# A change to a kernel

A Trainium2 kernel in raw Bass. Each change is traced through the code before it is run; then its result is given, and at the end why.

## The inputs

The reference program's inputs, by name, type and shape:

~~~text
x: float32 [4, 512, 512]
ctx_2048: float32 [4, 512, 512]
g_xattn: float32 [1]
g_ffn: float32 [1]
L0_ffn_gamma: float32 [512]
L0_ffn_beta: float32 [512]
L0_ffn_mu: float32 [512, 16, 128]
L0_ffn_scale: float32 [1]
L0_ffn_W1: float32 [16, 512, 128]
L0_ffn_b1: float32 [16, 128]
L0_ffn_W2: float32 [16, 128, 512]
L0_ffn_b2: float32 [16, 512]
~~~

## The kernel

This version passes the check below. Parts that the changes do not touch are left out, as marked.

~~~python
from contextlib import ExitStack
import concourse.bass as bass
from concourse import mybir
ALU = mybir.AluOpType
ACT = mybir.ActivationFunctionType
AX_X = mybir.AxisListType.X
F32 = mybir.dt.float32
F32R = mybir.dt.float32r
F16 = mybir.dt.float16
BF16 = mybir.dt.bfloat16
I32 = mybir.dt.int32
P = 128
# ... lines 13 to 15 left out
EXP_MASK = 0x7F800000
UNIT = 2.0 ** 13
LOGIT_ROOM = 60.0
def flamingo_block(nc, x, ctx_w, g_xattn, g_ffn, gamma, beta, mu, scale, w1, b1, w2, b2, out):
    B, N, D = x.shape
    _, E, S = mu.shape
    H = w1.shape[2]
    KD = D // P
    NT = N // P
    G = 4
    NG = E // G
    W = G * S
    assert S == P and H == P and N == 512 and D == 512 and W == 512 and NG == 4 and NT == 4 and KD == 4
    x_rows = x.rearrange("b n d -> (b n) d")
    ctx_rows = ctx_w.rearrange("b n d -> (b n) d")
# ... lines 31 to 35 left out
    with ExitStack() as es:
        def sb(name, shape, dt=F32):
            return es.enter_context(nc.sbuf_tensor(name, shape, dt))
        def sem(name):
            return es.enter_context(nc.semaphore(name))
        acc = [es.enter_context(nc.psum_tensor(f"acc{t}", [P, D], F32)) for t in range(NT)]
        ps_l = es.enter_context(nc.psum_tensor("ps_l", [P, N], F32))
        ps_zh = es.enter_context(nc.psum_tensor("ps_zh", [P, N], F32))
        ps_t = es.enter_context(nc.psum_tensor("ps_t", [P, N], F32))
        ps_y = es.enter_context(nc.psum_tensor("ps_y", [P, N], F32))
# ... lines 46 to 66 left out
        w1_max = sb("w1_max", [P, KD])
        w1_unit = sb("w1_unit", [P, 5])
# ... lines 69 to 71 left out
        work = sb("work", [P, 2, 2, D])
# ... lines 73 to 78 left out
        amax = sb("amax", [P, 2, 4])
        amax_all = sb("amax_all", [P, 2, 4])
        quant = sb("quant", [P, 2, 4])
# ... lines 82 to 95 left out
        def by_block(ap):
            return ap.rearrange("p (k c) -> p k c", c=P)
        with nc.sbuf_tensor("prod", [P, 2, D], F32) as prod:
            pass
        massT_hi = sb("massT_hi", [E, N], F32R)
        massT_lo = sb("massT_lo", [E, N], F32R)
        b2_raw, diag, ones = prod[0:E, 0, :], by_block(eT[:, 0, :]), hn[:, 0, :]
        with nc.sbuf_tensor("mu_raw", [P, KD, E * S], F32) as mu_raw, nc.sbuf_tensor("w1_raw", [P, KD, E * H], F32) as w1_raw:
# ... lines 104 to 108 left out
        eT_hi = sb("eT_hi", [P, G, N], F32R)
        eT_lo = sb("eT_lo", [P, G, N], F32R)
        h_hi = sb("h_hi", [P, G, H], F32R)
        h_lo = sb("h_lo", [P, G, H], F32R)
        z_hi = sb("z_hi", [P, N], F32R)
        z_lo = sb("z_lo", [P, N], F32R)
        last = sb("last", [P, NT, D])
        x1_dram = nc.dram_tensor("x1_dram", [B * N, D], F32, kind="Internal").ap()
        consts_in, b2_in, b1_in = sem("consts_in"), sem("b2_in"), sem("b1_in")
        mu_in = [sem(f"mu_in{i}") for i in range(KD)]
# ... lines 119 to 125 stand in the diff
        pool_const, ones_done = sem("pool_const"), sem("ones_done")
        tanh_done, dve_small, dve_w1 = sem("tanh_done"), sem("dve_small"), sem("dve_w1")
        mu_squared, mu_summed, mu_clamped, mu_rooted = sem("mu_squared"), sem("mu_summed"), sem("mu_clamped"), sem("mu_rooted")
        mu_added = sem("mu_added")
        mu_diag, mu_spread, mu_scaled, mu_hi_done, mu_lo_done = sem("mu_diag"), sem("mu_spread"), sem("mu_scaled"), sem("mu_hi_done"), sem("mu_lo_done")
        w1_all_max, w1_hi_done, w1_lo_done = sem("w1_all_max"), sem("w1_hi_done"), sem("w1_lo_done")
        w_amax_done, w_amax_all = sem("w_amax_done"), sem("w_amax_all")
        x_var_done, x_rstd_done = sem("x_var_done"), sem("x_rstd_done")
        q_scale_done, q_scaled, q_step_done = sem("q_scale_done"), sem("q_scaled"), sem("q_step_done")
        q_done, q_turned, q_copied = sem("q_done"), sem("q_turned"), sem("q_copied")
        prod_done, prod_scaled, prod_added = sem("prod_done"), sem("prod_scaled"), sem("prod_added")
        var1_done, rstd1_done, var2_done, rstd2_done = sem("var1_done"), sem("rstd1_done"), sem("var2_done"), sem("rstd2_done")
        ln_done, affine_done, squares_done, l2_done = sem("ln_done"), sem("affine_done"), sem("squares_done"), sem("l2_done")
        rl2_done, unit_done, unit_turned, uT_hi_done, uT_lo_done = (sem("rl2_done"), sem("unit_done"), sem("unit_turned"),
                                                                    sem("uT_hi_done"), sem("uT_lo_done"))
        dve_early, dve_link, pool_early, pool_link = sem("dve_early"), sem("dve_link"), sem("pool_early"), sem("pool_link")
        w2_half, w2_split, held = sem("w2_half"), sem("w2_split"), sem("held")
        l_done, y_done, h_done, z_done, t_done, f_done = (sem("l_done"), sem("y_done"), sem("h_done"), sem("z_done"),
                                                          sem("t_done"), sem("f_done"))
        exp_done, gelu_done, y_hi_done, z_hi_done, e_hi_done = (sem("exp_done"), sem("gelu_done"), sem("y_hi_done"),
                                                                sem("z_hi_done"), sem("e_hi_done"))
        rden_done, hn_done, hb_done, h_hi_done, h_lo_done = (sem("rden_done"), sem("hn_done"), sem("hb_done"),
                                                             sem("h_hi_done"), sem("h_lo_done"))
        y_lo_done, z_lo_done, eT_hi_done, eT_lo_done = sem("y_lo_done"), sem("z_lo_done"), sem("eT_hi_done"), sem("eT_lo_done")
        e_lo_done, e_sum_done = sem("e_lo_done"), sem("e_sum_done")
        mass_sum_done, mass_turned, mass_split, zr_done = (sem("mass_sum_done"), sem("mass_turned"), sem("mass_split"),
                                                            sem("zr_done"))
        sums_done, out_ready = sem("sums_done"), sem("out_ready")
        W1_LINKS, DVE_LINKS, POOL_LINKS = KD + 5, 72, 12
        EARLY_BANKS = (ps_y, ps_l, ps_zh, ps_t)
        FIRST_Q = 3 * NT
        class Chain:
            def __init__(self, engine, semaphore, start=0):
                self.engine, self.semaphore, self.start, self.count = engine, semaphore, start, 0
            def then(self, instruction):
                self.count += 1
                instruction.then_inc(self.semaphore, 1)
                self.engine.wait_ge(self.semaphore, self.start + self.count)
# ... lines 164 to 171 left out
        def nth_product(b, t, kb):
            return b * (NT * KD) + ((t // 2) * 2 * KD + 2 * kb + t % 2)
        def banks16(bank):
            return bank[:, 0:D // 2].bitcast(BF16)
        def u_view(u, par, t):
            return u[:, :].rearrange("p (a k n) -> p a k n", a=2, k=KD)[:, bass.ds(par, 1), :, t * P:(t + 1) * P].rearrange(
                "p a k n -> p (a k) n")
        mu_squares = [flat(eT[:, :, :])] + [flat(half_of[:, k:k + 2, :]).bitcast(F32) for half_of, k in ((mu_hi, 0), (mu_hi, 2), (mu_lo, 0))]
        def z_place(j, final):
# ... lines 181 to 186 stand in the diff
        @block.sync
        def _(sp):
# ... lines 189 to 195 stand in the diff
                sp.wait_ge(prod_added, nth_product(b, t, KD - 1) + 1)
                sp.dma_start(x1_dram[bass.ds(b * N + t * P, P), :], x1[:, t, :]).then_inc(x1_stored[t], 16)
            def load_b1(n, g):
                if n is not None:
                    sp.wait_ge(hb_done, n)
                sp.dma_start(b1_bc[:, :], b1_flat[bass.ds(g * W, W)].partition_broadcast(P)).then_inc(b1_in, 16)
            def load_w2(b, *experts):
                for e in experts:
                    sp.wait_ge(w2_split, b * E + e)
                    sp.dma_start(w2_raw[:, :], w2_dram[:, e % E, :]).then_inc(w2_in, 16)
            def outputs(b):
                for t in range(NT):
                    sp.wait_ge(out_written[t], (b + 1) * 16)
                    hold(sp)
                    sp.wait_ge(x1_stored[t], b * 16 + 16)
                    sp.dma_start(last[:, t, :], x1_dram[bass.ds(b * N + t * P, P), :]).then_inc(last_in[t], 16)
                for t in range(NT):
                    sp.wait_ge(out_ready, nth(b, t) + 1)
# ... lines 214 to 232 stand in the diff
            for t in range(NT):
                store_x1(0, t)
            sp.wait_ge(unit_turned, NT)
            for t in range(NT):
                load_ctx(1, t, 2 * NT + t, True)
                sp.wait_ge(x1_stored[t], 16)
                load_x(1, t)
            with sp.Fori(0, B - 1) as b:
# ... lines 241 to 252 left out
                sp.wait_ge(unit_turned, nth(b + 1, NT - 1) + 1)
# ... lines 254 to 257 left out
                for t in range(NT):
                    sp.wait_ge(x1_stored[t], b * 16 + 32)
# ... lines 260 to 271 left out
            for t in range(NT):
                sp.wait_ge(out_written[t], 16 * B + 16)
        @block.gpsimd
        def _(pool):
            def reduce_weights(b, t):
# ... lines 277 to 279 left out
                nc.gpsimd.partition_all_reduce(amax_all[:, w, :], amax[:, w, :], P, bass.bass_isa.ReduceOp.max).then_inc(w_amax_all, 1)
# ... lines 281 to 291 left out
            def l2(b, t):
                root(b, t, 3, squares_done, 4, half[:, :], l2_done)
            def round_(n, w, link, first=False):
# ... lines 295 to 299 left out
                nc.gpsimd.tensor_tensor(q16[:, w, :], a, m, ALU.subtract).then_inc(q_done, 1)
            def add(b, t, kb):
                pool.wait_ge(prod_scaled, nth_product(b, t, kb) + 1)
                nc.gpsimd.tensor_tensor(x1[:, t, :], x1[:, t, :], prod[:, t % 2, :], ALU.add).then_inc(prod_added, 1)
            def affine(b, t, link):
                y = y_of(b, t)
                pool.wait_ge(ln_done, nth(b, t) + 1)
                link.then(nc.gpsimd.tensor_tensor(y, y, gam[:, :], ALU.mult))
                nc.gpsimd.tensor_tensor(y, y, bet[:, :], ALU.add).then_inc(affine_done, 1)
            def split_w2(b, e):
                i, s = b * E + e, e % 2
                pool.wait_ge(w2_in, i * 16 + 16)
                pool.wait_ge(f_done, i + 1)
                hold(pool)
                nc.gpsimd.tensor_scalar(w2_hi[:, s, :], w2_raw[:, :], 1.0, 1.0, ALU.mult, ALU.mult).then_inc(w2_half, 1)
                pool.wait_ge(w2_half, i + 1)
                nc.gpsimd.tensor_tensor(w2_lo[:, s, :], w2_raw[:, :], w2_hi[:, s, :].bitcast(F32), ALU.subtract).then_inc(w2_split, 1)
# ... lines 317 to 325 left out
            def add_squares(k):
                pool.wait_ge(mu_squared, k + 1)
                total.then(nc.gpsimd.tensor_tensor(mu_squares[0], mu_squares[0], mu_squares[k], ALU.add))
# ... lines 329 to 337 left out
            for kb in (0, 1):
                for i in (0, 1):
                    add(0, i, kb)
            pool.wait_ge(mu_clamped, 1)
            nc.gpsimd.tensor_tensor(mu_norm[:, 1, :], mu_norm[:, 0, :], mhalf[:, :], ALU.pow).then_inc(mu_rooted, 1)
# ... lines 343 to 350 stand in the diff
            def low_mu(k):
                pool.wait_ge(mu_hi_done, k + 1)
                nc.gpsimd.tensor_tensor(mu_lo[:, k, :], mu_raw[:, k, :], mu_hi[:, k, :], ALU.subtract).then_inc(mu_lo_done, 1)
            both(rstd1, 0)
            both(lambda b, i: add(b, i, 0), 2)
            both(lambda b, i: add(b, i, 1), 2)
            both(rstd2, 0)
# ... lines 358 to 363 stand in the diff
            both(rstd2, 2)
            low_mu(1)
            both(lambda b, i: affine(b, i, link), 2)
            low_mu(2)
            both(l2, 2)
# ... lines 369 to 371 left out
            def batch(b, aside):
                link = Chain(pool, pool_link, b * POOL_LINKS)
                n_x, n_w = b * (2 * NT) + FIRST_Q, b * (2 * NT) + (FIRST_Q + NT)
                if not aside:
                    for e in range(E):
                        split_w2(b, e)
                    return
                x_rstd(b + 1, 0)
                split_w2(b, 0)
                x_rstd(b + 1, 1)
                split_w2(b, 1)
# ... lines 383 to 398 left out
                split_w2(b, 6)
# ... lines 400 to 404 left out
                split_w2(b, 7)
# ... lines 406 to 411 left out
                split_w2(b, 8)
                affine(b + 1, 0, link)
                add(b + 1, 3, 2)
                add(b + 1, 2, 3)
# ... lines 416 to 428 stand in the diff
                split_w2(b, 10)
                split_w2(b, 11)
                reduce_weights(b + 2, 0)
                reduce_weights(b + 2, 1)
                split_w2(b, 12)
                round_(n_w, 0, link)
                round_(n_w + 1, 1, link)
                split_w2(b, 13)
                reduce_weights(b + 2, 2)
                reduce_weights(b + 2, 3)
                split_w2(b, 14)
                round_(n_w + 2, 0, link)
                round_(n_w + 3, 1, link)
                split_w2(b, 15)
                assert link.count == POOL_LINKS, link.count
            with pool.Fori(0, B - 1) as b:
                batch(b, True)
            batch(B - 1, False)
        @block.scalar
# ... lines 448 to 457 stand in the diff
                nc.scalar.activation(wT[:, :, t * P:(t + 1) * P], by_block(banks16(bank)), ACT.Copy).then_inc(q_copied, 1)
            def keep_x(n, t, bank):
                act.wait_ge(q_turned, n + 1)
                nc.scalar.activation(qT[:, t, :, :], by_block(banks16(bank)), ACT.Copy).then_inc(q_copied, 1)
            def squares(b, t):
                act.wait_ge(affine_done, nth(b, t) + 1)
                w = t % 2
                scratch = eT[:, t, :] if isinstance(b, int) else work[:, w, 1, :]
                nc.scalar.activation(scratch, y_of(b, t), ACT.Square, accum_out=norm[:, w, 3:4]).then_inc(squares_done, 1)
            def unit(b, t):
                act.wait_ge(rl2_done, nth(b, t) + 1)
                nc.scalar.activation(y_of(b, t), y_of(b, t), ACT.Copy, scale=norm[:, t % 2, 5:6]).then_inc(unit_done, 1)
            def keep_u(b, t, par, bank):
                act.wait_ge(unit_turned, nth(b, t) + 1)
                hold(act)
                nc.scalar.activation(u_view(uT_hi, par, t), by_block(bank[:, :]), ACT.Copy).then_inc(uT_hi_done, 1)
# ... lines 474 to 480 left out
            def split_y(i, j, par):
                act.wait_ge(y_done, i + j + 1)
                hold(act)
                nc.scalar.activation(y_hi[:, j, :], ps_y[:, :], ACT.Copy, scale=y_scale[:, bass.ds(par * NT + j, 1)]).then_inc(y_hi_done, 1)
            def split_e(i, j):
                act.wait_ge(t_done, i + j + 1)
                nc.scalar.activation(e_hi[:, j, :, :], ps_t[:, :].rearrange("p (t s) -> p t s", s=S), ACT.Copy).then_inc(e_hi_done, 1)
            def split_z(i, j, final):
                bank, hi, _ = z_place(j, final)
                act.wait_ge(z_done, i + j + 1)
                nc.scalar.activation(hi, bank[:, :], ACT.Copy).then_inc(z_hi_done, 1)
# ... lines 492 to 512 left out
            def batch(b, follows):
                n_x, n_w = b * (2 * NT) + FIRST_Q, b * (2 * NT) + (FIRST_Q + NT)
                this, after = b % 2, (b + 1) % 2
                def aside(g, at):
# ... lines 517 to 539 left out
                    elif at == (2, "y0"):
                        unit(b + 1, 1)
                    elif at == (2, "e0"):
                        keep_u(b + 1, 0, after, ps_y)
                    elif at == (2, "z1"):
                        keep_u(b + 1, 1, after, ps_t)
                    elif at == (2, "e1"):
                        squares(b + 1, 2)
                    elif at == (2, "x2"):
                        squares(b + 1, 3)
                    elif at == (2, "z2"):
                        unit(b + 1, 2)
# ... lines 552 to 559 stand in the diff
                    elif at == (3, "y1"):
                        keep_w(n_w, 0, ps_l)
                    elif at == (3, "e1"):
                        scale_blocks(n_w + 2, 0)
                        scale_blocks(n_w + 3, 1)
                        keep_w(n_w + 1, 1, ps_y)
                    elif at == (3, "e2"):
                        keep_w(n_w + 2, 2, ps_y)
                    elif at == (3, "e3"):
                        keep_w(n_w + 3, 3, ps_l)
                for g in range(NG):
                    group(b, g, follows or g < NG - 1, after if g == NG - 1 else this, aside)
# ... lines 572 to 574 left out
            for k in range(KD):
# ... lines 576 to 580 left out
                keep(n + 1, n % NT + 1, ps_y)
# ... lines 582 to 584 left out
            def high_w1(k):
                act.wait_ge(w1_in[k], 16)
                if k == 0:
                    act.wait_ge(dve_w1, W1_LINKS)
                nc.scalar.activation(w1_hi[:, k, :], w1_raw[:, k, :], ACT.Copy, scale=w1_unit[:, 3:4]).then_inc(w1_hi_done, 1)
            def high_mu(k):
                act.wait_ge(mu_scaled, k + 1)
                nc.scalar.activation(mu_hi[:, k, :], mu_raw[:, k, :], ACT.Copy).then_inc(mu_hi_done, 1)
# ... lines 593 to 623 stand in the diff
                batch(b, True)
            batch(B - 1, False)
        @block.vector
        def _(dve):
            def statistics(src, w, link, done):
                link.then(nc.vector.bn_stats(stat[:, w, 0:6], src))
                hold(dve)
                link.then(nc.vector.bn_aggr(stat[:, w, 6:8], stat[:, w, 0:6]))
                nc.vector.tensor_scalar(stat[:, w, 7:8], stat[:, w, 7:8], LN_EPS, None, ALU.add).then_inc(done, 1)
            def standardise(dst, src, w, col, waits, n):
# ... lines 634 to 641 stand in the diff
                dve.wait_ge(w_amax_all, nth(b, t) + 1)
                link.then(nc.vector.tensor_scalar(w_dequant[:, :, t], amax_all[:, w, :], W_EPS, 1.0 / FP8_MAX, ALU.max, ALU.mult))
                nc.vector.reciprocal(quant[:, w, :], w_dequant[:, :, t]).then_inc(q_scale_done, 1)
            def x_stats(b, t, link):
                dve.wait_ge(x_in[t], b * 16 + 16)
                statistics(x1[:, t, :], t % 2, link, x_var_done)
            def x_scale(b, t, n, link, first=False):
                w = t % 2
                a = work[:, w, 0, :]
                dve.wait_ge(q_done, n - 1)
                link.then(standardise(a, x1[:, t, :], w, 0, x_rstd_done, nth(b, t)))
                link.then(nc.vector.tensor_reduce(amax[:, w, :], by_block(a), AX_X, ALU.max, apply_absolute_value=True))
                link.then(nc.vector.tensor_scalar(x_dequant[:, t, :], amax[:, w, :], ACT_EPS, 1.0 / FP8_MAX, ALU.max, ALU.mult))
                link.then(nc.vector.reciprocal(quant[:, w, :], x_dequant[:, t, :]))
                nc.vector.tensor_scalar(x_dequant[:, t, :], x_dequant[:, t, :], tgx[:, :], None, ALU.mult).then_inc(q_scale_done, 1)
            def step(n, w, link):
                a, m = work[:, w, 0, :], work[:, w, 1, :]
                dve.wait_ge(q_scaled, n + 1)
                link.then(nc.vector.tensor_scalar(m.bitcast(I32), a.bitcast(I32), EXP_MASK, None, ALU.bitwise_and))
                nc.vector.tensor_scalar(m, m, 2.0 ** -6, 1.5 * 2.0 ** 20, ALU.max, ALU.mult).then_inc(q_step_done, 1)
            def early_round(n, w, link):
# ... lines 663 to 667 left out
                nc.vector.tensor_tensor(q16[:, w, :], a, m, ALU.subtract).then_inc(q_done, 1)
            def dequants(t, link):
                link.then(nc.vector.tensor_tensor(dequant[:, t % 2, :, :], spread(x_dequant[:, t, :], NT), w_dequant[:, :, :], ALU.mult))
            def scale_product(b, t, kb, bank, first=False):
# ... lines 672 to 675 left out
                nc.vector.tensor_tensor(by_block(prod[:, w, :]), by_block(bank[:, :]), spread(dequant[:, w, kb, :]), ALU.mult).then_inc(prod_scaled, 1)
            def stats1(b, t, link):
                dve.wait_ge(prod_added, nth_product(b, t, KD - 1) + 1)
                statistics(x1[:, t, :], t % 2, link, var1_done)
            def stats2(b, t, link):
                y = y_of(b, t)
                if t >= 2 and not isinstance(b, int):
                    dve.wait_ge(unit_turned, nth(b, t) - 1)
                link.then(standardise(y, x1[:, t, :], t % 2, 1, rstd1_done, nth(b, t)))
                statistics(y, t % 2, link, var2_done)
# ... lines 686 to 688 left out
            def rl2(b, t, par, link):
                w = t % 2
                dve.wait_ge(l2_done, nth(b, t) + 1)
                link.then(nc.vector.tensor_scalar(norm[:, w, 4:5], norm[:, w, 4:5], L2_EPS, None, ALU.max))
                link.then(nc.vector.tensor_scalar(y_scale[:, bass.ds(par * NT + t, 1)], norm[:, w, 4:5], w1_unit[:, 4:5], None, ALU.mult))
                link.then(nc.vector.reciprocal(norm[:, w, 5:6], norm[:, w, 4:5]))
                nc.vector.tensor_scalar(norm[:, w, 5:6], norm[:, w, 5:6], UNIT, None, ALU.mult).then_inc(rl2_done, 1)
            def split_u(b, t, par, bank):
                dve.wait_ge(uT_hi_done, nth(b, t) + 1)
                nc.vector.tensor_tensor(u_view(uT_lo, par, t), by_block(bank[:, :]), u_view(uT_hi, par, t), ALU.subtract).then_inc(uT_lo_done, 1)
            def split_y(i, j, par):
                dve.wait_ge(y_hi_done, i + j + 1)
                nc.vector.scalar_tensor_tensor(y_lo[:, j, :], ps_y[:, :], y_scale[:, bass.ds(par * NT + j, 1)], y_hi[:, j, :].bitcast(F32),
                                               ALU.mult, ALU.subtract).then_inc(y_lo_done, 1)
# ... lines 703 to 719 left out
            def group(b, g, follows, par, aside):
# ... lines 721 to 723 left out
                nc.vector.reciprocal(rden[:, :], den[:, :]).then_inc(rden_done, 1)
                dve.wait_ge(rden_done, n)
                dve.wait_ge(h_done, n)
                nc.vector.tensor_tensor(hn[:, :, :], by_block(ps_y[:, :]), spread(rden[:, :]), ALU.mult).then_inc(hn_done, 1)
                dve.wait_ge(hn_done, n)
                dve.wait_ge(b1_in, n * 16)
                nc.vector.tensor_tensor(hn[:, :, :], hn[:, :, :], by_block(b1_bc[:, :]), ALU.add).then_inc(hb_done, 1)
# ... lines 731 to 751 left out
            def batch(b, follows):
                n_x, n_w = b * (2 * NT) + FIRST_Q, b * (2 * NT) + (FIRST_Q + NT)
                this, after = b % 2, (b + 1) % 2
                link = Chain(dve, dve_link, b * DVE_LINKS)
                def aside(g, at):
# ... lines 757 to 804 left out
                    elif at == (1, "y1"):
                        scale_product(b + 1, 2, 0, ps_l)
                    elif at == (1, "e1"):
                        stats1(b + 1, 1, link)
                        scale_product(b + 1, 3, 0, ps_y)
                    elif at == (1, "z2"):
                        scale_product(b + 1, 2, 1, ps_t)
                        stats2(b + 1, 0, link)
                    elif at == (1, "y2"):
                        scale_product(b + 1, 3, 1, ps_l)
                    elif at == (1, "e2"):
                        scale_product(b + 1, 2, 2, ps_y)
                    elif at == (1, "e3"):
                        scale_product(b + 1, 3, 2, ps_l)
                        stats2(b + 1, 1, link)
                        layernorm(b + 1, 0)
                    elif at == (2, "n"):
                        scale_product(b + 1, 2, 3, ps_zh)
                    elif at == (2, "h"):
                        scale_product(b + 1, 3, 3, ps_t)
# ... lines 825 to 850 stand in the diff
                    elif at == (3, "n"):
                        w_scale(b + 2, 0, n_w, link)
                        w_scale(b + 2, 1, n_w + 1, link)
                    elif at == (3, "z0"):
                        step(n_w, 0, link)
                        step(n_w + 1, 1, link)
                    elif at == (3, "z1"):
                        w_amax(b + 2, 2)
                        w_amax(b + 2, 3)
                    elif at == (3, "y1"):
                        w_scale(b + 2, 2, n_w + 2, link)
                        w_scale(b + 2, 3, n_w + 3, link)
                    elif at == (3, "e1"):
                        step(n_w + 2, 0, link)
                        step(n_w + 3, 1, link)
                for g in range(NG):
                    if g == NG - 1:
                        dve.wait_ge(e_sum_done, b * E + E)
                        nc.vector.tensor_copy(mass_sum[:, :, :], mass[:, bass.ds(this * NT, NT), :]).then_inc(mass_sum_done, 1)
                        nc.vector.tensor_reduce(z_row[:, :], mass[:, bass.ds(this * NT, NT), :], AX_X, ALU.add).then_inc(zr_done, 1)
                        dve.wait_ge(zr_done, b * 3 + 1)
                        nc.vector.reciprocal(z_inv[:, :], z_row[:, :]).then_inc(zr_done, 1)
                        dve.wait_ge(zr_done, b * 3 + 2)
                        nc.vector.tensor_scalar(z_inv[:, :], z_inv[:, :], tgf[:, :], None, ALU.mult).then_inc(zr_done, 1)
# ... lines 875 to 878 left out
                else:
                    dve.wait_ge(f_done, B * E + 2)
# ... lines 881 to 885 left out
            def w1_largest(k):
                dve.wait_ge(w1_in[k], 16)
                w.then(nc.vector.tensor_reduce(w1_max[:, k:k + 1], w1_raw[:, k, :], AX_X, ALU.max, apply_absolute_value=True))
# ... lines 889 to 894 left out
            def scale_mu(k):
                for i in range(NT):
                    cols = slice(i * W, (i + 1) * W)
                    ins = nc.vector.tensor_tensor(mu_raw[:, k, cols], mu_raw[:, k, cols], acc[i][:, :], ALU.mult)
                ins.then_inc(mu_scaled, 1)
# ... lines 900 to 903 left out
            def step_and_round(n):
                for i in (n, n + 1):
                    step(i, i % 2, link)
                for i in (n, n + 1):
                    early_round(i, i % 2, link)
# ... lines 909 to 915 left out
            for t in range(0, NT, 2):
# ... lines 917 to 920 left out
                step_and_round(NT + t)
            s = Chain(dve, dve_small)
            s.then(nc.vector.tensor_scalar(logit_scale[:, :], sc_in[:, :], 1.0 / (UNIT * UNIT), None, ALU.mult))
            s.then(nc.vector.tensor_reduce(shift[:, :], sc_in[:, :], AX_X, ALU.max, apply_absolute_value=True))
            s.then(nc.vector.tensor_scalar(shift[:, :], shift[:, :], LOGIT_ROOM, None, ALU.subtract))
            s.then(nc.vector.tensor_scalar(shift[:, :], shift[:, :], 0.0, -1.0, ALU.max, ALU.mult))
            dve.wait_ge(b2_in, 16)
            s.then(nc.vector.tensor_copy(b2_hi[:, :], b2_raw))
            s.then(nc.vector.tensor_tensor(b2_lo[:, :], b2_raw, b2_hi[:, :].bitcast(F32), ALU.subtract))
            dequants(0, link)
            dequants(1, link)
            products(0, 0)
            products(0, 1)
# ... lines 934 to 939 stand in the diff
                    dve.wait_ge(mu_spread, e - 3)
# ... lines 941 to 955 stand in the diff
            products(2, 0)
            both(lambda b, i: stats2(b, i, link), 0)
            products(2, 1)
            dve.wait_ge(mu_spread, E)
            scale_mu(0)
            both(layernorm, 0)
# ... lines 962 to 967 stand in the diff
            both(lambda b, i: rl2(b, i, 0, link), 0)
            both(lambda b, i: stats2(b, i, link), 2)
            low_w1(0)
            both(layernorm, 2)
            split_u(0, 0, 0, ps_t)
            split_u(0, 1, 0, ps_y)
            low_w1(1)
            low_w1(2)
            both(lambda b, i: rl2(b, i, 0, link), 2)
# ... lines 977 to 994 stand in the diff
        @block.tensor
        def _(pe):
            def three(out, terms, start=True, stop=True, check=True):
                todo = []
                for a_hi, a_lo, b_hi, b_lo in terms:
                    todo += [(a_hi, b_hi), (a_hi, b_lo), (a_lo, b_hi)]
                for n, (a, c) in enumerate(todo):
                    ins = nc.tensor.matmul(out, a, c, start=start and n == 0, stop=stop and n == len(todo) - 1,
                                           skip_group_check=not check)
                return ins
            def turn_q(n, w, bank):
                pe.wait_ge(q_done, n + 1)
                for kb in range(KD):
                    ins = nc.tensor.transpose(banks16(bank)[:, kb * P:(kb + 1) * P], q16[:, w, kb * P:(kb + 1) * P], ident16[:, :])
                ins.then_inc(q_turned, 1)
            def product(b, t, kb, bank, n_q):
                pe.wait_ge(q_copied, n_q)
                nc.tensor.matmul(bank[:, :], qT[:, t, kb, :], wT[:, kb, :], start=True, stop=True).then_inc(prod_done, 1)
            def turn_u(b, t, bank):
                pe.wait_ge(unit_done, nth(b, t) + 1)
                for kb in range(KD):
                    ins = nc.tensor.transpose(bank[:, kb * P:(kb + 1) * P], y_of(b, t)[:, kb * P:(kb + 1) * P], ident[:, :])
                ins.then_inc(unit_turned, 1)
# ... lines 1018 to 1021 left out
            def logits(i, j, g, par):
                cols = bass.ds(g * W + j * S, S)
                base = u_base(par)
                three(ps_l[:, :], [(mu_hi[:, k, cols], mu_lo[:, k, cols], uT_hi[:, bass.ds(base + k * N, N)],
                                    uT_lo[:, bass.ds(base + k * N, N)]) for k in range(KD)]).then_inc(l_done, 1)
            def project(i, j, g, par):
                cols = bass.ds(g * W, W)
                base = u_base(par)
                three(ps_y[:, :], [(uT_hi[:, bass.ds(base + (k * N + j * P), P)], uT_lo[:, bass.ds(base + (k * N + j * P), P)],
                                    w1_hi[:, k, cols], w1_lo[:, k, cols]) for k in range(KD)]).then_inc(y_done, 1)
            def turn(i, j):
                pe.wait_ge(exp_done, i + j + 1)
                for t in range(NT):
                    ins = nc.tensor.transpose(ps_t[:, t * P:(t + 1) * P], eT[:, j, t * P:(t + 1) * P], ident[:, :])
                ins.then_inc(t_done, 1)
# ... lines 1037 to 1039 left out
            def slot_pass(i, j, t, n):
                cols = slice(j * H, (j + 1) * H)
                return one(n, ps_y[:, cols], e_hi[:, j, t, :], e_lo[:, j, t, :], y_hi[:, t, cols], y_lo[:, t, cols], t == 0, t == NT - 1)
            def slots(i, j):
                pe.wait_ge(e_lo_done, i + j + 1)
                for t in range(NT):
                    for n in range(3):
                        ins = slot_pass(i, j, t, n)
                if j == G - 1:
                    ins.then_inc(h_done, 1)
# ... lines 1050 to 1058 left out
            def expand(i, j, first=False, final=False):
                pe.wait_ge(z_lo_done, i + j + 1)
                pe.wait_ge(w2_split, i + j + 1)
                for t in range(NT):
                    for n in range(3):
                        ins = expand_pass(j, t, n, first, final)
                ins.then_inc(f_done, 1)
            def expand_pass(j, t, n, first, final):
                _, hi, lo = z_place(j, final)
                rows = slice(t * P, (t + 1) * P)
                return one(n, acc[t][:, :], hi[:, rows], lo[:, rows], w2_hi[:, j % 2, :], w2_lo[:, j % 2, :], first, False, check=False)
            def batch(b, follows):
                n_x, n_w = b * (2 * NT) + FIRST_Q, b * (2 * NT) + (FIRST_Q + NT)
                this, after = b % 2, (b + 1) % 2
                plan = {
                    (0, "c1"): ("x", 0), (0, "b1"): ("x", 1), (0, "a2"): ("p", 0, 0), (0, "c2"): ("p", 1, 0), (0, "b2"): ("p", 0, 1),
                    (0, "c3"): ("p", 1, 1),
                    (1, "bs"): ("x", 2), (1, "as"): ("p", 0, 2), (1, "a0"): ("x", 3), (1, "c0"): ("p", 1, 2), (1, "b0"): ("p", 0, 3),
# ... lines 1077 to 1083 stand in the diff
                    plan[(3, "a1")] = ("m",)
                bank_of = {"a": ps_t, "b": ps_y, "c": ps_l}
                def read(g, place):
                    what = plan.get((g % NG, place))
                    if what is None:
# ... lines 1089 to 1126 left out
                def turn_masses():
                    pe.wait_ge(mass_sum_done, b + 1)
                    for t in range(NT):
                        ins = nc.tensor.transpose(ps_t[0:E, t * P:(t + 1) * P], mass_sum[:, t, :], ident[:, :])
                    ins.then_inc(mass_turned, 1)
# ... lines 1132 to 1136 left out
                for g in range(NG):
# ... lines 1138 to 1196 left out
                    for t in range(NT):
                        for k in range(3):
                            ins = expand_pass(G - 1, t, k, False, False)
                            if t == NT - 1 and k == 2:
                                ins.then_inc(f_done, 1)
                            slot_pass(i + G, 1, t, k)
                    if g == NG - 1:
                        pe.wait_ge(mass_split, b * 2 + 2)
                        pe.wait_ge(e_lo_done, i + G + 3)
                        for t in range(NT):
                            for k in range(3):
                                ins = mass_pass(t, k)
                                if t == NT - 1 and k == 2:
                                    ins.then_inc(sums_done, 1)
# ... lines 1211 to 1235 left out
            pe.wait_ge(mu_added, KD - 1)
            for e in range(E):
                ins = nc.tensor.matmul(acc[0][:, e:e + 1], mu_squares[0][:, e * S:(e + 1) * S], ones[:, 0:1], start=True, stop=True)
            ins.then_inc(mu_summed, 1)
            for e in range(E):
                pe.wait_ge(mu_diag, e + 1)
                nc.tensor.matmul(acc[e // G][:, e % G * S:(e % G + 1) * S], ones, diag[:, e % 4, :], start=True, stop=True).then_inc(mu_spread, 1)
# ... lines 1243 to 1245 left out
            for kb in range(KD):
                early_product(2, kb)
                early_product(3, kb)
            pe.wait_ge(prod_scaled, NT * KD)
            for t, bank in enumerate((ps_t, ps_y, ps_l, ps_zh)):
# ... lines 1251 to 1253 left out
            pe.wait_ge(mu_lo_done, KD)
            for j in range(G):
# ... lines 1256 to 1258 left out
                if j == 0:
                    pe.wait_ge(w1_lo_done, KD)
                else:
                    pe.wait_ge(y_lo_done, j)
                project(0, j, 0, 0)
# ... lines 1264 to 1276 stand in the diff
_INS = ["x", "ctx_2048", "g_xattn", "g_ffn", "L0_ffn_gamma", "L0_ffn_beta", "L0_ffn_mu", "L0_ffn_scale",
        "L0_ffn_W1", "L0_ffn_b1", "L0_ffn_W2", "L0_ffn_b2"]
def kernel(**inputs):
    import numpy as _np
    import concourse.bacc as _bacc
# ... lines 1282 to 1293 left out
~~~

## The check

Each version is built for the chip and then run in the instruction-level simulator with its race detector on. The run must end, and the outputs must be finite and agree with the reference within bounds. A version can fail by a data race, a semaphore race, a deadlock, NaN or inf, wrong values, a read of memory that it has not written, or a refusal by the build. The simulator fills memory that was never written with NaN and refuses most reads of bytes that still belong to an earlier tile.

## Change 1, to the kernel above

~~~diff
--- before.py
+++ after.py
@@ -119,7 +119,7 @@
         w1_in = [sem(f"w1_in{i}") for i in range(KD)]
         w2_in = sem("w2_in")
         x_in = [sem(f"x_in{t}") for t in range(NT)]
-        ctx_in = [sem(f"ctx_in{i}") for i in range(2)]
+        ctx_in = [sem(f"ctx_in{t}") for t in range(NT)]
         x1_stored = [sem(f"x1_stored{t}") for t in range(NT)]
         last_in = [sem(f"last_in{t}") for t in range(NT)]
         out_written = [sem(f"out_written{t}") for t in range(NT)]
@@ -181,6 +181,8 @@
             if final:
                 return (ps_zh, ps_l, ps_y, ps_zh)[j], y_hi[:, j, :], y_lo[:, j, :]
             return ps_zh, z_hi[:, :], z_lo[:, :]
+        def ctx_place(b, t):
+            return prod[:, t % 2, :] if isinstance(b, int) and b == 0 and t >= 2 else work[:, t % 2, 0, :]
         def y_of(b, t):
             return work[:, t % 2, t // 2 if isinstance(b, int) else 0, :]
         block = es.enter_context(nc.Block())
@@ -189,7 +191,7 @@
             def load_ctx(b, t, n, later):
                 if later:
                     sp.wait_ge(q_done, n - 1)
-                sp.dma_start(work[:, t % 2, 0, :], ctx_rows[bass.ds((b % B) * N + t * P, P), :]).then_inc(ctx_in[t % 2], 16)
+                sp.dma_start(ctx_place(b, t), ctx_rows[bass.ds((b % B) * N + t * P, P), :]).then_inc(ctx_in[t], 16)
             def load_x(b, t):
                 sp.dma_start(x1[:, t, :], x_rows[bass.ds((b % B) * N + t * P, P), :]).then_inc(x_in[t], 16)
             def store_x1(b, t):
@@ -214,19 +216,18 @@
                     sp.dma_start(out_rows[bass.ds(b * N + t * P, P), :], last[:, t, :]).then_inc(out_written[t], 16)
             for t in range(NT):
                 sp.sem_inc(out_written[t], 16)
-            for t in range(2):
+            for t in range(NT):
                 load_ctx(0, t, t, False)
             for dst, src in ((gx, g_xattn), (gf, g_ffn), (sc_in, scale), (gam, gamma), (bet, beta)):
                 sp.dma_start(dst[:, :], src.partition_broadcast(P)).then_inc(consts_in, 16)
             for t in range(NT):
                 load_x(0, t)
             sp.dma_start(mu_raw[:, 0, :], mu_dram[:, 0]).then_inc(mu_in[0], 16)
-            for t in range(2, NT):
-                load_ctx(0, t, t, True)
             for k in range(1, KD):
                 sp.dma_start(mu_raw[:, k, :], mu_dram[:, k]).then_inc(mu_in[k], 16)
             for k in range(KD):
                 sp.dma_start(w1_raw[:, k, :].rearrange("p (c h) -> p c h", h=H), w1_dram[:, k]).then_inc(w1_in[k], 16)
+            sp.wait_ge(q_scaled, NT)
             sp.dma_start(b2_raw, b2).then_inc(b2_in, 16)
             load_b1(None, 0)
             sp.dma_start(w2_raw[:, :], w2_dram[:, 0, :]).then_inc(w2_in, 16)
@@ -343,8 +344,6 @@
             for kb in (2, 3):
                 for i in (0, 1):
                     add(0, i, kb)
-            pool.wait_ge(dve_w1, KD + 1)
-            nc.gpsimd.partition_all_reduce(w1_unit[:, 1:2], w1_unit[:, 0:1], P, bass.bass_isa.ReduceOp.max).then_inc(w1_all_max, 1)
             def both(stage, t):
                 stage(0, t)
                 stage(0, t + 1)
@@ -358,6 +357,8 @@
             both(lambda b, i: add(b, i, 2), 2)
             both(lambda b, i: affine(b, i, link), 0)
             both(lambda b, i: add(b, i, 3), 2)
+            pool.wait_ge(dve_w1, KD + 1)
+            nc.gpsimd.partition_all_reduce(w1_unit[:, 1:2], w1_unit[:, 0:1], P, bass.bass_isa.ReduceOp.max).then_inc(w1_all_max, 1)
             both(rstd1, 2)
             both(l2, 0)
             low_mu(0)
@@ -416,13 +417,13 @@
                 affine(b + 1, 1, link)
                 add(b + 1, 3, 3)
                 l2(b + 1, 0)
+                l2(b + 1, 1)
                 rstd1(b + 1, 2)
-                l2(b + 1, 1)
+                split_w2(b, 9)
                 rstd1(b + 1, 3)
-                split_w2(b, 9)
                 rstd2(b + 1, 2)
+                affine(b + 1, 2, link)
                 rstd2(b + 1, 3)
-                affine(b + 1, 2, link)
                 affine(b + 1, 3, link)
                 l2(b + 1, 2)
                 l2(b + 1, 3)
@@ -448,10 +449,13 @@
         def _(act):
             def scale_blocks(n, w):
                 act.wait_ge(q_scale_done, n + 1)
-                a = work[:, w, 0, :]
+                a = source = work[:, w, 0, :]
+                if isinstance(n, int) and 2 <= n < NT:
+                    source = ctx_place(0, n)
+                    act.wait_ge(q_done, n - 1)
                 for kb in range(KD):
                     cols = slice(kb * P, (kb + 1) * P)
-                    ins = nc.scalar.activation(a[:, cols], a[:, cols], ACT.Copy, scale=quant[:, w, kb:kb + 1])
+                    ins = nc.scalar.activation(a[:, cols], source[:, cols], ACT.Copy, scale=quant[:, w, kb:kb + 1])
                 ins.then_inc(q_scaled, 1)
             def keep_w(n, t, bank):
                 act.wait_ge(q_turned, n + 1)
@@ -552,8 +556,8 @@
                     elif at == (2, "y2"):
                         keep_u(b + 1, 2, after, ps_l)
                         unit(b + 1, 3)
-                    elif at == (2, "e2"):
-                        keep_u(b + 1, 3, after, ps_y)
+                    elif at == (2, "e3"):
+                        keep_u(b + 1, 3, after, ps_l)
                     elif at == (3, "x0"):
                         scale_blocks(n_w, 0)
                         scale_blocks(n_w + 1, 1)
@@ -593,31 +597,32 @@
             def both(stage, t):
                 stage(0, t)
                 stage(0, t + 1)
-            high_w1(0)
-            high_w1(1)
             high_mu(0)
-            high_w1(2)
             high_mu(1)
             both(squares, 0)
+            high_w1(0)
             high_mu(2)
             both(unit, 0)
-            high_w1(3)
+            high_w1(1)
             keep_u(0, 0, 0, ps_t)
             keep_u(0, 1, 0, ps_y)
             high_mu(3)
+            high_w1(2)
+            high_w1(3)
             both(squares, 2)
             both(unit, 2)
             keep_u(0, 2, 0, ps_l)
             keep_u(0, 3, 0, ps_zh)
             for j in range(G):
                 exp(0, j, False)
-                n = 2 * NT + j // 2 * 2
                 split_y(0, j, 0)
+                n = 2 * NT + j
                 if j % 2 == 0:
                     scale_blocks(n, 0)
                     scale_blocks(n + 1, 1)
                 split_e(0, j)
-                if j % 2 == 1:
+                if j >= 2:
+                    n = 2 * NT + 2 * (j - 2)
                     keep_w(n, n % NT, acc[n % NT])
                     keep_w(n + 1, n % NT + 1, acc[n % NT + 1])
             with act.Fori(0, B - 1) as b:
@@ -634,8 +639,8 @@
                 dve.wait_ge(waits, n + 1)
                 return nc.vector.tensor_scalar(dst, src, stat[:, w, 6:7], norm[:, w, col:col + 1], ALU.subtract, ALU.mult)
             def w_amax(b, t):
-                dve.wait_ge(ctx_in[t % 2], b * 32 + (t // 2) * 16 + 16)
-                nc.vector.tensor_reduce(amax[:, t % 2, :], by_block(work[:, t % 2, 0, :]), AX_X, ALU.max,
+                dve.wait_ge(ctx_in[t], b * 16 + 16)
+                nc.vector.tensor_reduce(amax[:, t % 2, :], by_block(ctx_place(b, t)), AX_X, ALU.max,
                                         apply_absolute_value=True).then_inc(w_amax_done, 1)
             def w_scale(b, t, n, link):
                 w = t % 2
@@ -825,26 +830,27 @@
                         layernorm(b + 1, 1)
                     elif at == (2, "z0"):
                         rl2(b + 1, 0, after, link)
+                        rl2(b + 1, 1, after, link)
+                    elif at == (2, "y0"):
                         stats1(b + 1, 2, link)
-                    elif at == (2, "y0"):
-                        rl2(b + 1, 1, after, link)
-                        stats1(b + 1, 3, link)
                     elif at == (2, "e0"):
                         split_u(b + 1, 0, after, ps_y)
+                        stats1(b + 1, 3, link)
                         stats2(b + 1, 2, link)
                     elif at == (2, "z1"):
                         split_u(b + 1, 1, after, ps_t)
-                        stats2(b + 1, 3, link)
                         layernorm(b + 1, 2)
                     elif at == (2, "y1"):
+                        stats2(b + 1, 3, link)
+                    elif at == (2, "e1"):
                         layernorm(b + 1, 3)
                     elif at == (2, "z2"):
                         rl2(b + 1, 2, after, link)
                     elif at == (2, "y2"):
                         rl2(b + 1, 3, after, link)
                         split_u(b + 1, 2, after, ps_l)
-                    elif at == (2, "e2"):
-                        split_u(b + 1, 3, after, ps_y)
+                    elif at == (2, "e3"):
+                        split_u(b + 1, 3, after, ps_l)
                     elif at == (3, "s"):
                         w_amax(b + 2, 0)
                         w_amax(b + 2, 1)
@@ -934,6 +940,7 @@
             w1_largest(0)
             dve.wait_ge(mu_summed, 1)
             nc.vector.tensor_scalar(mu_norm[:, 0, :], acc[0][:, 0:E], L2_EPS * L2_EPS, None, ALU.max).then_inc(mu_clamped, 1)
+            w1_largest(1)
             dve.wait_ge(mu_rooted, 1)
             for e in range(E):
                 if e >= 4:
@@ -941,15 +948,6 @@
                 nc.vector.tensor_scalar(diag[:, e % 4, :], ident[:, :], mu_norm[:, 1, e:e + 1], UNIT, ALU.mult, ALU.mult).then_inc(mu_diag, 1)
             products(0, 2)
             products(0, 3)
-            for k in range(1, KD):
-                w1_largest(k)
-            w.then(nc.vector.tensor_reduce(w1_unit[:, 0:1], w1_max[:, :], AX_X, ALU.max))
-            dve.wait_ge(w1_all_max, 1)
-            w.then(nc.vector.tensor_scalar(w1_unit[:, 2:3].bitcast(I32), w1_unit[:, 1:2].bitcast(I32), EXP_MASK, None, ALU.bitwise_and))
-            w.then(nc.vector.tensor_scalar(w1_unit[:, 2:3], w1_unit[:, 2:3], 2.0 ** -100, 2.0 ** -14, ALU.max, ALU.mult))
-            w.then(nc.vector.reciprocal(w1_unit[:, 3:4], w1_unit[:, 2:3]))
-            w.then(nc.vector.tensor_scalar(w1_unit[:, 4:5], w1_unit[:, 2:3], 1.0 / UNIT, None, ALU.mult))
-            assert w.count == W1_LINKS
             both(lambda b, i: stats1(b, i, link), 0)
             dequants(2, link)
             dequants(3, link)
@@ -962,6 +960,15 @@
             products(2, 2)
             scale_mu(1)
             products(2, 3)
+            w1_largest(2)
+            w1_largest(3)
+            w.then(nc.vector.tensor_reduce(w1_unit[:, 0:1], w1_max[:, :], AX_X, ALU.max))
+            dve.wait_ge(w1_all_max, 1)
+            w.then(nc.vector.tensor_scalar(w1_unit[:, 2:3].bitcast(I32), w1_unit[:, 1:2].bitcast(I32), EXP_MASK, None, ALU.bitwise_and))
+            w.then(nc.vector.tensor_scalar(w1_unit[:, 2:3], w1_unit[:, 2:3], 2.0 ** -100, 2.0 ** -14, ALU.max, ALU.mult))
+            w.then(nc.vector.reciprocal(w1_unit[:, 3:4], w1_unit[:, 2:3]))
+            w.then(nc.vector.tensor_scalar(w1_unit[:, 4:5], w1_unit[:, 2:3], 1.0 / UNIT, None, ALU.mult))
+            assert w.count == W1_LINKS
             scale_mu(2)
             both(lambda b, i: stats1(b, i, link), 2)
             scale_mu(3)
@@ -977,18 +984,23 @@
             low_w1(3)
             split_u(0, 2, 0, ps_l)
             split_u(0, 3, 0, ps_zh)
+            def amax_and_scale(t):
+                for i in (t, t + 1):
+                    w_amax(1, i)
+                for i in (t, t + 1):
+                    w_scale(1, i, 2 * NT + i, link)
             for j in range(G):
-                t, n = j // 2 * 2, 2 * NT + j // 2 * 2
-                if j % 2 == 0:
-                    for i in (t, t + 1):
-                        w_amax(1, i)
-                    for i in (t, t + 1):
-                        w_scale(1, i, 2 * NT + i, link)
+                if j == 0:
+                    amax_and_scale(0)
                 split_y(0, j, 0)
                 split_eT(0, j, False)
                 split_e(0, 0, j, 0)
-                if j % 2 == 0:
-                    step_and_round(n)
+                if j == 0:
+                    step_and_round(2 * NT)
+                elif j == 1:
+                    amax_and_scale(2)
+                elif j == 2:
+                    step_and_round(2 * NT + 2)
             with dve.Fori(0, B - 1) as b:
                 batch(b, True)
             batch(B - 1, False)
@@ -1077,7 +1089,7 @@
                     (1, "a1"): ("p", 1, 3), (1, "c1"): ("p", 2, 0), (1, "b1"): ("p", 3, 0), (1, "a2"): ("p", 2, 1), (1, "c2"): ("p", 3, 1),
                     (1, "b2"): ("p", 2, 2), (1, "c3"): ("p", 3, 2),
                     (2, "bs"): ("p", 2, 3), (2, "as"): ("p", 3, 3),
-                    (2, "b0"): ("u", 0), (2, "a1"): ("u", 1), (2, "c2"): ("u", 2), (2, "b2"): ("u", 3),
+                    (2, "b0"): ("u", 0), (2, "a1"): ("u", 1), (2, "c2"): ("u", 2), (2, "c3"): ("u", 3),
                     (3, "c1"): ("w", 0), (3, "b1"): ("w", 1), (3, "b2"): ("w", 2), (3, "c3"): ("w", 3),
                 } if follows else {}
                 if follows:
@@ -1264,13 +1276,15 @@
                 if j >= 1:
                     pe.wait_ge(e_sum_done, j)
                 turn(0, j)
-                if j % 2 == 1:
-                    for n in (j - 1, j):
+                if j == 2:
+                    for n in (0, 1):
                         turn_q(2 * NT + n, n % 2, acc[n])
             pe.wait_ge(exp_done, G)
             pe.wait_ge(y_lo_done, G)
             for j in range(G):
                 slots(0, j)
+            for n in (2, 3):
+                turn_q(2 * NT + n, n % 2, acc[n])
             with pe.Fori(0, B - 1) as b:
                 batch(b, True)
             batch(B - 1, False)
~~~

### Trace

**Step 1. The hunks, in order.**
- `ctx_in` grows from two semaphores to NT, one per t.
- `ctx_place(b, t)` is new. For literal b == 0 and t >= 2 it gives `prod[:, t % 2, :]`, otherwise `work[:, t % 2, 0, :]`.
- `load_ctx` uses it and increments `ctx_in[t]`. All four batch-0 loads become unconditional, and `b2_raw` waits `q_scaled >= NT`.
- Pool: the w1 `partition_all_reduce` moves after the kb 3 adds. In `batch`, `l2(b+1,1)`, `split_w2(b,9)` and `affine(b+1,2)` move.
- ACT: `scale_blocks` reads `ctx_place` for n = 2, 3 and waits `q_done`. `keep_u` 3 moves to e3 and `ps_l`. The prologue order of `high_w1` and the position of `keep_w` change.
- DVE: `w_amax` counts, g = 2 asides, the place of the w1 chain, and the tail loop.
- PE: u 3 moves from b2 to c3. `turn_q` 8, 9 go to j == 2, and 10, 11 go after the slots.

**Step 2. Counts on `ctx_in[t]`.** `load_ctx(0,t)` brings 16 and `load_ctx(1,t)` brings 32. `w_amax` waits `b * 16 + 16`: 16 at b = 0, 32 at b = 1. One semaphore now covers one t, so two loads in flight never share one. The later load for the same t is held by `q_done`. The counts agree.

**Step 3. Who owns `prod` at the start?** DMA writes `prod[:,0]` and `prod[:,1]` for t = 2, 3. Readers are `w_amax(0,2)` and `w_amax(0,3)` (after `ctx_in[t]`), then ACT `scale_blocks(2)` and `(3)`. The next writer is the b2 DMA into `prod[0:E, 0, :]`, after `sp.wait_ge(q_scaled, NT)`. The fourth increment comes from n = 3 on the same ACT queue, so both reads are done. `w_amax` precedes them through `w_amax_all` and `q_scale_done`. DVE `products` come after `b2_in` and the two b2 copies. `massT_hi` and `massT_lo` reuse those bytes, but they hold masses, and `turn_masses` runs only inside `batch`. The order is complete.

**Step 4. Can `scale_blocks(2)` overwrite `work[:,0,0]` too soon?** It waits `q_done >= n - 1`: 1 for n = 2, 2 for n = 3. `early_round(0)` reads `a` and gives the first `q_done`, and n = 1 gives the second. Slot w = n % 2 is thus free. The dependence runs DVE round 0 → ACT 2 → `q_scaled` 3 → DVE step 2. DVE's weight loop is left out; the diff leaves it untouched. `n_x` and `n_w` are at least 12, so batch calls keep the old source even where n is a literal.

**Step 5. Does the new SP wait stop the queue?** All mu and w1 loads are issued before it. `q_scaled` 4 needs the ctx loads, the constants and `mu_in[0]`, all issued before the wait, and Pool reductions, DVE rounding and PE's turns 0 and 1. `load_b1`, the w2 load and the stores come later, and DVE wants `b2_in` only after its early rounds. No cycle.

**Step 6. The w1 chain.** Links: four `w1_largest`, one reduce, four after the wait, which is 9 = KD + 5. Pool waits `dve_w1 >= 5` after `add(…,3)` for t = 2, 3. Those adds need `products(2,3)`, which DVE issues before `w1_largest(2)`. Pool's `affine` 0 needs `ln_done` from `both(layernorm, 0)`, also earlier. So DVE reaches five links and Pool answers. `rl2` reads `w1_unit[:, 4:5]` after the chain, as before.

**Step 7. ACT prologue.** `high_mu(0)` waits `mu_scaled` 1; `scale_mu(0)` follows `dve.wait_ge(mu_spread, E)`. When `squares` overwrite `eT`, PE has therefore finished reading `diag`. `high_w1(0)` waits nine links, which need neither `squares` nor `unit`. DVE then asks for `w1_hi_done` 1 at `low_w1(0)` after `rl2` 0; ACT gives it after `squares` 0. `split_u` 0 and 1 need `keep_u` 0 and 1, placed after `high_w1(1)`; `low_w1(2)` needs `high_w1(2)`, which stands behind `high_mu(3)`, hence `scale_mu(3)`, issued earlier. `rl2` 2 needs `squares` 2, after `high_w1(3)`. All run forward.

**Step 8. The tail loop.**
- DVE j = 0: amax and scale 8, 9, then rounds giving `q_done` 10.
- DVE j = 1: `w_amax(1,2)` waits `ctx_in[2] >= 32`. SP's load waits `q_done >= 9`, and t = 3 waits 10. Both are met.
- ACT j = 2: `scale_blocks(10)` needs `q_scale_done` 11, given in DVE j = 1. `keep_w` 8 and 9 follow `split_e`, and PE turns 8 and 9 after `turn(0,2)`.
- DVE j = 2: rounds 10, 11. Reuse of `q16` presumably waits for turns 8, 9 (those lines are left out); PE makes the turns after `turn(0,2)`, which needs only `exp_done` 3 and earlier sums.
- PE: the slots need `e_lo_done` 4, from ACT `split_e(0,3)`, which precedes `keep_w` 10 and 11. Turns 10 and 11 then release ACT.

`acc` is next written by `expand`, which waits `z_lo_done`. That follows ACT's `split_z`, queued behind `keep_w`. ScalarE is a strict FIFO queue in the Trainium skill's PSUM page, so the bank reads come first.

**Step 9. Group 2, the Pool order against DVE.** DVE z0 now waits for `l2` 1, hence for `squares` 1. ACT must have that before `unit` 1 at y0, for `unit` 1 itself depends on it. Its exact place is left out. Pool's `l2` 1 no longer sits behind `rstd1` 2, whose statistics DVE makes at y0, after z0; the two moves match. Then y0 `stats1` 2 → `rstd1` 2 → `split_w2` 9. Expand 9 also waits `z_lo_done` of z1, and DVE makes that after y0, so this split adds no cycle. Next: e0 `stats1` 3 and `stats2` 2; Pool `rstd1` 3, `rstd2` 2; z1 `layernorm` 2; `affine` 2; y1 `stats2` 3; `rstd2` 3; e1 `layernorm` 3; `affine` 3; `l2` 2; z2 `rl2` 2. Each consumer follows its producer.

**Step 10. Shared scratch in group 2.** `stats1` 2 writes `stat[:,0]` after `layernorm` 0. `stats1` 3 writes `stat[:,1]` after `layernorm` 1, which precedes z0. `stats2` 2 and 3 overwrite `work` only after `unit_turned` counts nth(b,t) - 1, that is, units 0 and 1 turned; these are met at b0 and a1. `squares` 2 writes `norm[:,0,3]` after `unit` 0, so `l2` 0 has read it. Link totals do not change, since each call is only moved.

**Step 11. u 3 in `ps_l`.** PE c3 fills `ps_l`; ACT and DVE read it at e3. That pairing already appears: (1, "c3") with e3 `ps_l`, and (3, "c3") with `keep_w` at e3 `ps_l`. `unit` 3 is at ACT y2, before c3's need. The next `ps_l` write is the logits of iteration 3, which read that very u and so need its split; the wait itself lies in left-out lines. SP's `unit_turned` wait merely moves later.

**Step 12. Weighing.** No fault stands. The riskiest new access is the ctx load into `prod`, closed by `sp.wait_ge(q_scaled, NT)` and ACT's `q_done` wait. What remains open is PE's unseen release of `ps_l` after c3 and the place of ACT's `squares` 1. The forecast is that the version will pass.

Verdict before the run: it passes the check (chance of passing: 85 in 100).

### Result

The version passed the check.

## Why change 1 passed

A near version failed with a semaphore race:

~~~text
SemaphoreRace: DVE (I-1845) waits for semaphore $116 ctx_in0 >= 16, which can be met by SP (I-56) (incremented it to 16) and also by SP (I-58) (incremented it to 32): on hardware the wait may pass after either.
~~~

From that version to this one:

~~~diff
--- before.py
+++ after.py
@@ -120,5 +120,5 @@
         w2_in = sem("w2_in")
         x_in = [sem(f"x_in{t}") for t in range(NT)]
-        ctx_in = [sem(f"ctx_in{i}") for i in range(2)]
+        ctx_in = [sem(f"ctx_in{t}") for t in range(NT)]
         x1_stored = [sem(f"x1_stored{t}") for t in range(NT)]
         last_in = [sem(f"last_in{t}") for t in range(NT)]
@@ -192,5 +192,5 @@
                 if later:
                     sp.wait_ge(q_done, n - 1)
-                sp.dma_start(ctx_place(b, t), ctx_rows[bass.ds((b % B) * N + t * P, P), :]).then_inc(ctx_in[t % 2], 16)
+                sp.dma_start(ctx_place(b, t), ctx_rows[bass.ds((b % B) * N + t * P, P), :]).then_inc(ctx_in[t], 16)
             def load_x(b, t):
                 sp.dma_start(x1[:, t, :], x_rows[bass.ds((b % B) * N + t * P, P), :]).then_inc(x_in[t], 16)
@@ -640,5 +640,5 @@
                 return nc.vector.tensor_scalar(dst, src, stat[:, w, 6:7], norm[:, w, col:col + 1], ALU.subtract, ALU.mult)
             def w_amax(b, t):
-                dve.wait_ge(ctx_in[t % 2], b * 32 + (t // 2) * 16 + 16)
+                dve.wait_ge(ctx_in[t], b * 16 + 16)
                 nc.vector.tensor_reduce(amax[:, t % 2, :], by_block(ctx_place(b, t)), AX_X, ALU.max,
                                         apply_absolute_value=True).then_inc(w_amax_done, 1)
~~~

The easiest break was in the ctx loads of batch 0. The change issues all four at once, `for t in range(NT): load_ctx(0, t, t, False)`. In the earlier kernel loads 2 and 3 passed `sp.wait_ge(q_done, n - 1)`, so load 2 waited for a rounding that followed the amax of load 0.

The near version lacked that order and still shared `ctx_in[t % 2]`. Loads 0 and 2 both added 16 to `ctx_in0`. The wait for t = 0, `b * 32 + (t // 2) * 16 + 16`, was 16, so either load could meet it. The message says so: DVE's wait for 16 can be met by SP I-56 or I-58. These are likely loads 0 and 2.

With `ctx_in[t]` and `b * 16 + 16`, each count has one source. Batch 1's load for t brings 32, but it first waits for `q_done` of 7 + t, by which time `w_amax(0, t)` is done.

The deciding rule is in the message. The Trainium skill's DMA page describes the same hazard and advises one semaphore per in-flight slot, because a DMA's 16 increments land separately. Two loads in flight could therefore fill the count with neither complete. No chip run of the near version is shown.

The trace in hindsight. The forecast was right. Step 2 decided it: "two loads in flight never share one", with 16 at b = 0, 32 at b = 1 and `q_done` before the second load. The near message confirms that point, though step 12 ranks the `prod` load as riskiest.

Step 8 skips a link: as printed, ACT's `split_e` raises `e_hi_done`, and the instruction that raises `e_lo_done` is left out. Step 8's assumption about `q16` reuse, step 9's place of `squares` 1 and step 11's release of `ps_l` rest on left-out lines. The pass shows that none of them failed in the simulator; it settles nothing about the chip.

To carry over. When a change drops the wait that separated two DMA loads on one semaphore, recheck each lower wait on it: unless something else orders the later load's increment after that wait, or after the increments that the wait counts, either load can meet it; here each load in flight got its own semaphore and its own count.
